# A change to a kernel

A Trainium2 kernel in raw Bass. Each change is traced through the code before it is run; then its result is given, and at the end why.

## The inputs

From the reference program:

~~~python
kernel_name = 'mk_decoder_preln_d1_seqx_r8_0a733c'
~~~

The reference program's inputs, by name, type and shape:

~~~text
x: float32 [32, 64, 512]
ctx_4096: float32 [32, 64, 512]
pos_BxS2: int32 [32, 64]
mask_BxSxS2_ik0: int32 [32, 64, 64]
L0_attn_w_q: float32 [512, 512]
L0_attn_w_k: float32 [512, 512]
L0_attn_w_v: float32 [512, 512]
L0_attn_w_o: float32 [512, 512]
L0_xattn_Wq: float32 [512, 4096]
L0_xattn_Wk: float32 [512, 1024]
L0_xattn_Wv: float32 [512, 1024]
L0_xattn_Wo: float32 [4096, 512]
L0_ffn_gate: float32 [8, 16]
L0_ffn_kernel: float32 [512, 512]
L0_ffn_bias: float32 [512]
L0_ffn_lora_A: float32 [16, 32, 512]
L0_ffn_lora_B: float32 [16, 512, 32]
L0_ffn_lora_A_shared: float32 [32, 512]
L0_ffn_lora_B_shared: float32 [512, 32]
~~~

## The kernel

This version passes the check below. Parts that the changes do not touch are left out, as marked.

~~~python
import numpy as np
import concourse.bass as bass
from concourse import mybir
F32 = mybir.dt.float32
F32R = mybir.dt.float32r
I32 = mybir.dt.int32
ALU = mybir.AluOpType
ACT = mybir.ActivationFunctionType
AX = mybir.AxisListType
P = 128
BATCH, SEQ, HIDDEN = 32, 64, 512
TOKENS = BATCH * SEQ
TILES = TOKENS // P
BLOCK = 512
NB = TOKENS // BLOCK
TPB = BLOCK // P
KC = HIDDEN // P
EPS = 1e-5
H1, D1 = 32, 16
HPG1 = P // D1
G1 = H1 // HPG1
SETS = 2
# ... lines 23 to 28 left out
LB, NLORA, RANK = 8, 16, 32
NPC = P // RANK
NCH = NLORA // NPC
def need(engine, semaphore, value):
    if not isinstance(value, int) or value > 0:
        engine.wait_ge(semaphore, value)
# ... lines 35 to 38 left out
def product3(nc, out, chunks, before=lambda c: None):
# ... lines 40 to 44 left out
        mm = nc.tensor.matmul(out, ll, rh, start=False, stop=(c == last))
# ... lines 46 to 60 left out
    def sb(self, name, shape, dt=F32):
        return self.stack.enter_context(self.nc.sbuf_tensor(self.prefix + name, shape, dt))
    def ps(self, name, shape=(P, 512)):
        return self.stack.enter_context(self.nc.psum_tensor(self.prefix + name, list(shape), F32))
# ... lines 65 to 70 left out
        self.index, self.parts = index, parts
# ... lines 72 to 77 left out
    def finish_vector(self, nc, dve, part=0):
        tiles, first = self.parts[part], self.var_base + self.before(part)
        cols = slice(tiles[0], tiles[-1] + 1)
# ... lines 81 to 88 left out
    def finish_scalar(self, nc, act, part=0):
        cols = slice(self.parts[part][0], self.parts[part][-1] + 1)
# ... lines 91 to 97 left out
        tr = nc.tensor.transpose(out[:, c * P:(c + 1) * P], src[:, c * P:(c + 1) * P], ident[:, :])
# ... lines 99 to 103 left out
class KeysAndValues:
    def __init__(self, nc, m, base, banks, x, norm1, ident, drams, wv1_hi, wv1_lo):
# ... lines 106 to 109 left out
        def sb(name, at, shape, dt=F32):
            return nc.alloc_sbuf_tensor_at("p1_" + name, shape, dt, offset=base + at)
# ... lines 112 to 124 left out
        ps_r, ps_k, ps_v = banks
# ... lines 126 to 136 left out
        part_hi, ready = {w: m.sem(f"p1_part_hi_{w}") for w in "kv"}, {w: m.sem(f"p1_ready_{w}") for w in "kv"}
        c_part, c_ready = m.sem("p1_c_part"), m.sem("p1_c_ready")
        k_done, v_done, k_terms, k_added, v_copied = (m.sem("p1_" + n) for n in ("k_done", "v_done", "k_terms", "k_added", "v_copied"))
        k_stored, v_stored = [m.sem(f"p1_k_stored{i}") for i in range(2)], [m.sem(f"p1_v_stored{i}") for i in range(2)]
        wv1_in, wv1_part, wv1_ready = (m.sem("p1_" + n) for n in ("wv1_in", "wv1_part", "wv1_ready"))
        self.k_stored, self.tables_out, self.v_done, self.c_ready = k_stored, tables_out, v_done, c_ready
# ... lines 143 to 266 left out
        def vector(dve, extra):
# ... lines 268 to 270 left out
            def value_weights_lo(n):
                h, c = n // KC, n % KC
                dve.wait_ge(part_hi["v"], n + 1)
                cols = slice(h * BLOCK, (h + 1) * BLOCK)
                nc.vector.tensor_tensor(w_lo["v"][:, c, cols], raw["v"][:, c, cols], w_hi["v"][:, c, cols], ALU.subtract).then_inc(ready["v"], 1)
            def key_weights_lo(i):
                dve.wait_ge(part_hi["k"], i + 1)
                cols = slice(i * D2, (i + 1) * D2)
                nc.vector.tensor_tensor(w_lo["k"][:, :, cols], raw["k"][:, :, cols], w_hi["k"][:, :, cols], ALU.subtract).then_inc(ready["k"], 1)
# ... lines 280 to 282 left out
            def rotate(b, i):
# ... lines 284 to 288 left out
                rotate_terms(nc, ps_k[i % 2], cos_t[:, ds(b * BLOCK, BLOCK)], sin_t[:, ds(b * BLOCK, BLOCK)], k_out[i % 2], rb[i % 2]).then_inc(k_terms, 1)
            def first():
# ... lines 291 to 315 left out
        def tensor(pe, extra):
            def keys(b, i, before=lambda c: None):
                need(pe, k_terms, b * KVH + i - 1)
                cols = slice(i * D2, (i + 1) * D2)
                product3(nc, ps_k[i % 2][:, :], [(w_hi["k"][:, c, cols], w_lo["k"][:, c, cols], c_hi[b % 2][:, c, :], c_lo[b % 2][:, c, :])
                                                 for c in range(KC)], before).then_inc(k_done, 1)
            def values(b, i):
                need(pe, v_copied, i - TPB + 1 if b == 0 and i < TPB + 2 else b * KVH + i - 1)
                t, h = i % TPB, i // TPB
                tile, cols = slice(t * P, (t + 1) * P), slice(h * BLOCK, (h + 1) * BLOCK)
                product3(nc, values_bank(b, i)[:, :], [(c_hi[b % 2][:, c, tile], c_lo[b % 2][:, c, tile], w_hi["v"][:, c, cols], w_lo["v"][:, c, cols])
                                                 for c in range(KC)]).then_inc(v_done, 1)
            def first_values():
                for c in range(KC):
                    pe.wait_ge(c_ready, c + 1)
                    pe.wait_ge(ready["v"], c + 1)
                    for i in range(TPB):
# ... lines 333 to 336 left out
                        mm = nc.tensor.matmul(out, cl, wh, start=False, stop=(c == KC - 1))
                        if c == KC - 1:
                            mm.then_inc(v_done, 1)
            def first():
# ... lines 341 to 349 left out
                pe.wait_ge(row_in, 16 * TILES)
                for n in range(2 * NB):
                    blk, part = n // 2, n % 2
                    need(pe, row_copied, n - 1)
                    for t in range(TPB):
                        tr = nc.tensor.transpose(ps_r[part][:, t * P:(t + 1) * P], rows(blk * TPB + t)[:, part * D2:(part + 1) * D2], ident[:, :])
                    tr.then_inc(row_turned, 1)
# ... lines 357 to 364 left out
            blocks(first, body)
        self.sync, self.gpsimd, self.scalar, self.vector, self.tensor = sync, gpsimd, scalar, vector, tensor
def self_attention(nc, stack_type, x, norm1, norm2, ident, wv_dram, wq_dram, wk_dram, wo_dram, heads_dram, first_drams):
    with stack_type() as stack:
        m = Memory(nc, stack, "p3_")
# ... lines 370 to 380 stand in the diff
        raw = {w: m.sb(f"raw_{w}", [P, KC, P]) for w in "qk"}
        w_hi = {w: m.sb(f"w{w}_hi", [P, KC, P], F32R) for w in "qk"}
        w_lo = {w: m.sb(f"w{w}_lo", [P, KC, P], F32R) for w in "qk"}
# ... lines 384 to 407 stand in the diff
        part_hi = {w: m.sem(f"part_hi_{w}") for w in "qko"}
        ready = {w: m.sem(f"ready_{w}") for w in "qko"}
        heads_in, zeroed = m.sem("heads_in"), m.sem("zeroed")
        done = {"q": m.sem("q_done"), "k": m.sem("k_done")}
        q_spread, k_spread = m.sem("q_spread"), m.sem("k_spread")
# ... lines 413 to 423 stand in the diff
            return it % NB
        def value_parts(it, r, j):
            g, tiles = group_of(it), slice(block_of(it) * TPB, (block_of(it) + 1) * TPB)
            src = v1[r * SEQ:(r + 1) * SEQ, tiles, g * P:(g + 1) * P].rearrange("p t (c j d) -> p t c j d", j=2, d=D1)
            dst = v_x[it % 2][j * SEQ:(j + 1) * SEQ, :, :, j * D1:(j + 1) * D1].rearrange("p (t r) c d -> p t r c d", r=2)
            return dst[:, :, r, :, :], src[:, :, :, j, :]
        @block.sync
        def _(sp):
            kv.sync(sp)
            sp.dma_start(heads[:, :], heads_dram).then_inc(heads_in, 16)
# ... lines 434 to 440 left out
        def split_hi(act, w, g, after, count):
            need(act, raw_in[w], (g + 1) * 16)
            need(act, after, count)
            dst, src = (wo_hi[:, :], wo_raw[:, :]) if w == "o" else (w_hi[w][:, :, :], raw[w][:, :, :])
            nc.scalar.activation(dst, src, ACT.Copy).then_inc(part_hi[w], 1)
        def split_lo(dve, w, g):
            need(dve, part_hi[w], g + 1)
            if w == "o":
                sub = nc.vector.tensor_tensor(wo_lo[:, :], wo_raw[:, :], wo_hi[:, :], ALU.subtract)
            else:
                sub = nc.vector.tensor_tensor(w_lo[w][:, :, :], raw[w][:, :, :], w_hi[w][:, :, :], ALU.subtract)
            sub.then_inc(ready[w], 1)
        @block.tensor
        def _(pe):
# ... lines 455 to 503 stand in the diff
                need(pe, ready["o"], group_of(it) + 1)
                need(pe, y_added, it * 2 + t // 2)
                product3(nc, ps_y[:, t % 2, :], [(o_hi[:, t * P:(t + 1) * P], o_lo[:, t * P:(t + 1) * P],
                                                  wo_hi[:, :], wo_lo[:, :])]).then_inc(y_done, 1)
            def turn_tile(t):
                need(pe, xn_ready, t + 1)
                need(pe, tile_lo, t - 1)
                for c in range(KC):
                    tr = nc.tensor.transpose(ps_t[t % 2][:, c * P:(c + 1) * P], xn[t % 2][:, c * P:(c + 1) * P], ident[:, :])
                tr.then_inc(transposed, 1)
            def values(t):
# ... lines 515 to 518 left out
                product3(nc, ps_v[t % 2][:, :], [(xt_hi[:, c, tile], xt_lo[:, c, tile], wv_hi[:, c, :], wv_lo[:, c, :])
                                                 for c in range(KC)]).then_inc(v_done, 1)
# ... lines 521 to 525 left out
            for t in range(TILES):
                if 0 < t < TILES - 1:
                    turn_tile(t + 1)
                values(t)
                if t == 8:
                    project("q", 0)
                if t == 9:
                    project("k", 0)
# ... lines 534 to 588 stand in the diff
            def tile_parts_hi(t):
                need(act, transposed, t + 1)
                need(act, kv.wv1_ready, KC)
                nc.scalar.activation(xt_hi[:, :, t * P:(t + 1) * P], ps_t[t % 2].rearrange("p (c n) -> p c n", c=KC), ACT.Copy).then_inc(tile_hi, 1)
            def copy_values(t):
                need(act, v_done, t + 1)
                nc.scalar.activation(v1[:, t, :], ps_v[t % 2][:, :], ACT.Copy).then_inc(v_copied, 1)
            def beside_values(b, i):
                if b == NB - 1 and i == 0:
                    norm1.finish_scalar(nc, act)
                if b == NB - 1 and i == KVH - 1:
                    tile_parts_hi(0)
                    tile_parts_hi(1)
            kv.scalar(act, beside_values)
            for t in range(1, TILES):
                if t > 1:
                    tile_parts_hi(t)
# ... lines 606 to 669 stand in the diff
                need(dve, y_added, it * 2 + pair)
                xs = x[:, first:first + 2, :]
                nc.vector.tensor_tensor(xs, ps_y[:, :, :], xs, ALU.add).then_inc(y_added, 1)
                if group_of(it) == G1 - 1:
                    need(dve, y_added, it * 2 + pair + 1)
                    for t in range(2):
                        norm2.collect(nc, first + t)
            def normalise_tile(t):
                need(dve, transposed, t - 1)
                norm1.apply(nc, xn[t % 2][:, :], t).then_inc(xn_ready, 1)
# ... lines 680 to 689 left out
            kv.vector(dve, beside_values)
            need(dve, kv.tables_out, 16 * 2 * NB)
            need(dve, kv.k_stored[0], 16 * NB * KVH // 2)
            for t in range(TILES):
                if 0 < t < TILES - 1:
                    normalise_tile(t + 1)
# ... lines 696 to 747 stand in the diff
                pool.wait_ge(v_placed, it + 1)
            kv.gpsimd(pool)
            need(pool, kv.v_done, NB * KVH)
            for buffer in v_x:
# ... lines 752 to 764 stand in the diff
        SCALE = 1.0 / float(np.sqrt(np.float32(D2)))
        ITS, H = KVH * NB, HPG2
        PAIR, UT = 2, TPB // 2
        UB = UT * P // SEQ
        SETS = PAIR * UB
        HALVES = 2 * ITS
        base = nc.sbuf_base
# ... lines 772 to 784 left out
        pn = [m.sb(f"pn{i}", [P, SETS, SEQ]) for i in range(2)]
        xn = [pn[i].rearrange("p j k -> p (j k)") for i in range(2)]
        pt_hi, pt_lo = (m.sb(n, [P, UT, H * SEQ], F32R) for n in ("pt_hi", "pt_lo"))
        mx, total, inv = (m.sb(n, [P, SETS]) for n in ("mx", "total", "inv"))
        o_hi, o_lo = (m.sb(n, [P, UT, H, 2, SEQ], F32R) for n in ("o_hi", "o_lo"))
        ps_s, ps_p = m.ps("ps_s"), m.ps("ps_p")
        ps_q, ps_o, ps_y = ([m.ps(f"{n}{i}") for i in range(2)] for n in ("ps_q", "ps_o", "ps_y"))
        ps_t = ps_o
# ... lines 793 to 798 left out
        s_done, s_bound, s_max, s_shifted = m.sem("s_done"), m.sem("s_bound"), m.sem("s_max"), m.sem("s_shifted")
        p_exp, p_sum, p_inv, p_norm, p_turned = (m.sem(n) for n in ("p_exp", "p_sum", "p_inv", "p_norm", "p_turned"))
        pt_part, pt_ready = m.sem("pt_part"), m.sem("pt_ready")
        pv_done, out_hi, out_lo, y_done, y_added = (m.sem(n) for n in ("pv_done", "out_hi", "out_lo", "y_done", "y_added"))
        def projections_over(engine):
            engine.wait_ge(q_done, ITS * H)
            engine.wait_ge(q_terms, ITS * H)
# ... lines 806 to 813 left out
        def _(sp):
# ... lines 815 to 827 left out
            for r in range(2):
                sp.dma_start(bound[r * SEQ:(r + 1) * SEQ, :, :].bitcast(I32), mask_dram).then_inc(mask_in, 16)
# ... lines 830 to 840 left out
        def split_q_hi(act, g, h):
            need(act, raw_in["q"][h % 2], (2 * g + h // 2 + 1) * 16)
            need(act, q_done, (g * NB - 1) * H + h + 1)
            nc.scalar.activation(w_hi["q"][h][:, :], raw["q"][h % 2][:, :], ACT.Copy).then_inc(part_hi["q"], 1)
# ... lines 845 to 847 left out
        def split_o_hi(act, g, h):
            need(act, raw_in["o"][h], (g + 1) * 16)
            need(act, y_done, g * NB * TPB)
            nc.scalar.activation(w_hi["o"][h][:, :], raw["o"][h][:, :], ACT.Copy).then_inc(part_hi["o"], 1)
# ... lines 852 to 855 left out
        def _(pe):
# ... lines 857 to 863 left out
            def scores(n):
# ... lines 865 to 876 left out
                mm.then_inc(s_done, 1)
            def turn(n):
                need(pe, p_norm, n + 1)
                need(pe, pt_ready, n)
                for t in range(UT):
                    for pair in range(PAIR):
                        i = t * PAIR + pair
                        tr = nc.tensor.transpose(ps_p[:, i * P:(i + 1) * P],
                                                 pn[n % 2][:, pair * UB + 2 * t:pair * UB + 2 * t + 2, :].rearrange("p b k -> p (b k)"), ident[:, :])
                tr.then_inc(p_turned, 1)
            def mix(n):
                it, half = n // 2, n % 2
                need(pe, v_ready, it + 1)
                need(pe, pt_ready, n + 1)
                need(pe, out_lo, n)
                for t in range(UT):
                    tile = slice((half * UT + t) * P, (half * UT + t + 1) * P)
                    for i, (v, pt) in enumerate(((v_hi, pt_hi), (v_hi, pt_lo), (v_lo, pt_hi))):
                        for r in range(2):
                            rows = slice(r * SEQ, (r + 1) * SEQ)
                            mm = nc.tensor.matmul(ps_o[r][:, t * H * SEQ:(t + 1) * H * SEQ], v[rows, tile], pt[rows, t, :],
                                                  start=(i == 0), stop=(i == 2))
                mm.then_inc(pv_done, 1)
            def output(n, t):
                if n < 0:
                    return
                need(pe, out_lo, n + 1)
                need(pe, ready["o"], 4 * (n // 2 // NB) + H)
                need(pe, y_added, n * UT + t - 1)
                for h in range(H):
                    oh, ol = (o[:, t, h, :, :].rearrange("p r q -> p (r q)") for o in (o_hi, o_lo))
                    nc.tensor.matmul(ps_y[t][:, :], oh, w_hi["o"][h][:, :], start=(h == 0), stop=False)
                    nc.tensor.matmul(ps_y[t][:, :], oh, w_lo["o"][h][:, :], start=False, stop=False)
                    mm = nc.tensor.matmul(ps_y[t][:, :], ol, w_hi["o"][h][:, :], start=False, stop=(h == H - 1))
                mm.then_inc(y_done, 1)
# ... lines 912 to 980 left out
            def exponentials(n):
                if n >= HALVES:
                    return
                need(act, s_shifted, n + 1)
                need(act, p_norm, n)
                nc.scalar.activation(p[:, :, :], s[:, :, :], ACT.Exp, scale=SCALE).then_inc(p_exp, 1)
# ... lines 987 to 990 left out
            def outputs_hi(n):
                if n < 0:
                    return
                need(act, pv_done, n + 1)
                need(act, y_done, n * UT)
                for r in range(2):
                    nc.scalar.activation(o_hi[:, :, :, r, :], ps_o[r][:, :].rearrange("p (t h q) -> p t h q", t=UT, h=H), ACT.Copy).then_inc(out_hi, 1)
# ... lines 998 to 1066 left out
            def invert(n):
                need(dve, p_exp, n + 1)
                nc.vector.tensor_reduce(total[:, :], p[:, :, :], AX.X, ALU.add).then_inc(p_sum, 1)
                need(dve, p_sum, n + 1)
                need(dve, p_norm, n)
                nc.vector.reciprocal(inv[:, :], total[:, :]).then_inc(p_inv, 1)
# ... lines 1073 to 1083 left out
            def outputs_lo(n):
                if n < 0:
                    return
                for r in range(2):
                    need(dve, out_hi, 2 * n + r + 1)
                    d = nc.vector.tensor_tensor(o_lo[:, :, :, r, :], ps_o[r][:, :].rearrange("p (t h q) -> p t h q", t=UT, h=H),
                                                o_hi[:, :, :, r, :], ALU.subtract)
                d.then_inc(out_lo, 1)
            def add(n, t):
                if n < 0:
                    return
                g, tile = output_of(n)
                need(dve, y_done, n * UT + t + 1)
                nc.vector.tensor_tensor(x[:, tile + t, :], ps_y[t][:, :], x[:, tile + t, :], ALU.add).then_inc(y_added, 1)
                if g == KVH - 1:
                    need(dve, y_added, n * UT + t + 1)
                    norm3.collect(nc, tile + t)
# ... lines 1101 to 1184 left out
            def normalise_p(n):
                need(pool, p_inv, n + 1)
                need(pool, p_turned, n - 1)
                nc.gpsimd.tensor_tensor(pn[n % 2][:, :, :], p[:, :, :], inv[:, :].unsqueeze(2).broadcast_to([P, SETS, SEQ]),
                                        ALU.mult).then_inc(p_norm, 1)
# ... lines 1190 to 1222 left out
class LoraLinear:
    BYTES = 96 * 1024
    def __init__(self, nc, m, base, banks, dead, x, norm3, ident, drams):
        self.nc, self.dead, self.x, self.norm3, self.ident = nc, dead, x, norm3, ident
# ... lines 1227 to 1231 left out
        def sb(name, shape, dt=F32):
            size = 4 * int(np.prod(shape[1:]))
            t = nc.alloc_sbuf_tensor_at("p5_" + name, shape, dt, offset=base + self.used)
            self.used += size
            return t
# ... lines 1237 to 1242 left out
        self.gate, self.eye = sb("gate", [P, NCH, LB]), sb("eye", [P, RANK])
# ... lines 1244 to 1258 left out
        self.ps_a, self.ps_t, self.ps_r, self.ps_y = banks
        self.ps_b = self.ps_a
        self.loads = {n: m.sem("lora_" + n + "_in") for n in ("pick", "la", "lb", "shared", "w")}
        self.zeroed, self.picked, self.w_part, self.w_ready = (m.sem("lora_" + n) for n in ("zeroed", "picked", "w_part", "w_ready"))
# ... lines 1263 to 1268 left out
        self.y_done, self.y_added, self.biased = (m.sem("lora_" + n) for n in ("y_done", "y_added", "biased"))
# ... lines 1270 to 1293 left out
        for part in (*self.b_hi, *self.b_lo):
# ... lines 1295 to 1338 left out
        for part in (self.a_hi, self.a_lo):
            self.nc.vector.memset(part[:, :, :].bitcast(F32), 0.0).then_inc(self.zeroed, 1)
    def picks(self, dve):
        dve.wait_ge(self.loads["pick"], 16 * (NPC + 1))
        for k in range(NCH):
            self.nc.vector.tensor_tensor(self.pick[:, k, :, :], self.gate[:, k, :].unsqueeze(2).broadcast_to([P, LB, RANK]),
                                         self.eye[:, :].unsqueeze(1).broadcast_to([P, LB, RANK]), ALU.mult).then_inc(self.picked, 1)
# ... lines 1346 to 1348 left out
    def shared_parts_lo(self, dve):
        dve.wait_ge(self.zeroed, 6)
# ... lines 1351 to 1379 left out
    def add(self, dve, n):
        for t in self.tiles(n):
            u = t % self.GT
            need(dve, self.y_done, t + 1)
            need(dve, self.biased, t + 1)
            need(dve, self.stored[u], n * 16)
            self.nc.vector.tensor_tensor(self.y[u][:, :], self.ps_y[u][:, :], self.x[:, t, :], ALU.add).then_inc(self.y_added, 1)
    def combine_a(self, pe):
        pe.wait_ge(self.picked, NCH)
        pe.wait_ge(self.loads["la"], 16)
        for c in range(KC):
            need(pe, self.a_copied, c - 1)
            for k in range(NCH):
                mm = self.nc.tensor.matmul(self.ps_a[c % 2][:, 0:LB * RANK], self.la[:, k, c * P:(c + 1) * P],
                                           self.pick[:, k, :, :].rearrange("p b r -> p (b r)"), start=(k == 0), stop=(k == NCH - 1))
            mm.then_inc(self.a_done, 1)
    def combine_b(self, pe):
        pe.wait_ge(self.loads["lb"], 16)
        for half in range(LB // NPC):
            need(pe, self.a_copied, KC - 1 + half)
            for k in range(NCH):
                mm = self.nc.tensor.matmul(self.ps_b[half][:, :], self.pick[:, k, half * NPC:(half + 1) * NPC, :].rearrange("p b r -> p (b r)"),
                                           self.lb[:, k, :], start=(k == 0), stop=(k == NCH - 1))
            mm.then_inc(self.bm_done, 1)
    def turn(self, pe, n):
        for t in self.tiles(n):
            need(pe, self.xn_ready, t + 1)
            need(pe, self.tile_lo, t - 1)
            transpose_chunks(self.nc, self.ps_t[t % self.GT], self.xn[t % self.GT], self.ident).then_inc(self.transposed, 1)
# ... lines 1409 to 1417 left out
    def linear(self, pe, n):
        q = n % 2
        need(pe, self.w_ready, 1)
        for t in self.tiles(n):
# ... lines 1422 to 1433 left out
            self.nc.tensor.matmul(self.ps_y[u][:, :], self.r_lo[:, tile], bh, start=False, stop=True).then_inc(self.y_done, 1)
def decoder_layer(nc, stack_type, x, ctx, pos, mask, wq1, wk1, wv1, wo1, wq2, wk2, wv2, wo2, gate, wf, bias, la, lb, las, lbs,
# ... lines 1436 to 1438 left out
    with stack_type() as stack:
# ... lines 1440 to 1444 left out
        xs, ident = m.sb("x_sb", [P, TILES, HIDDEN]), m.sb("ident", [P, P])
# ... lines 1446 to 1448 left out
        norm1 = Norm(buffers, semaphores, 0, (whole,), 0, 0)
        norm2 = Norm(buffers, semaphores, 1, (whole,), TILES + 1, 1)
        norm3 = Norm(buffers, semaphores, 2, (range(rest), range(rest, TILES)), 2 * (TILES + 1), 2)
        Norm.x = xs
        self_attention(nc, stack_type, xs, norm1, norm2, ident, wv1.rearrange(by_chunk, p=P), wq1.rearrange(by_chunk, p=P),
                       wk1.rearrange(by_chunk, p=P), wo1, heads_c,
                       (x.rearrange(by_tile, p=P), ident_c, pos, table_c, ctx.rearrange(by_chunk, p=P), wk2.rearrange(by_chunk, p=P),
                        wv2.rearrange(by_chunk, p=P), k_scr, v_scr, cos_scr, sin_scr))
        with stack_type() as inner:
            mi = Memory(nc, inner, "b_")
            bound = mi.sb("bound", [P, BATCH, SEQ])
            cross_attention(nc, stack_type, xs, norm2, norm3, bound, ident, mask.rearrange("(b q) k -> q b k", q=SEQ), cos_scr, sin_scr,
                            wq2.rearrange(by_chunk, p=P), wo2, k_scr, v_scr,
                            (gate, eye_c, la.rearrange("(k q) n -> q k n", q=P), lb.rearrange("(k q) n -> q k n", q=P),
                             las.rearrange(by_chunk, p=P), lbs, wf.rearrange(by_chunk, p=P), bias, out.rearrange(by_tile, p=P)))
def rotary_table():
    inv_freq = (np.float32(1.0) / np.power(np.float32(10000.0), np.arange(0, D2, 2, dtype=np.float32) / np.float32(D2))).astype(np.float32)
# ... lines 1466 to 1471 stand in the diff
    from contextlib import ExitStack
    a = {k: np.asarray(v) for k, v in inputs.items()}
    arrays = {
        "x": a["x"].reshape(TOKENS, HIDDEN),
# ... lines 1476 to 1482 stand in the diff
        "la": a["L0_ffn_lora_A"].reshape(NLORA * RANK, HIDDEN),
# ... lines 1484 to 1491 stand in the diff
    nc = bacc.Bacc("TRN2", target_bir_lowering=False, num_devices=1)
    given, args = {}, []
    for name, value in arrays.items():
        value = np.ascontiguousarray(value)
        dt = mybir.dt.uint32 if name == "pos" else mybir.dt.from_np(value.dtype)
        if name == "pos":
            value = value.view(np.uint32)
# ... lines 1499 to 1504 left out
~~~

## The check

Each version is built for the chip and then run in the instruction-level simulator with its race detector on. The run must end, and the outputs must be finite and agree with the reference within bounds. A version can fail by a data race, a semaphore race, a deadlock, NaN or inf, wrong values, a read of memory that it has not written, or a refusal by the build. The simulator fills memory that was never written with NaN and refuses most reads of bytes that still belong to an earlier tile.

## Change 1, to the kernel above

~~~diff
--- before.py
+++ after.py
@@ -370,11 +370,10 @@
         SCALE = 1.0 / float(np.sqrt(np.float32(D1)))
         ITS = G1 * NB
         BB = BLOCK // SEQ
-        UNITS, UB = 2, BB // 2
-        PARTS, PB = 4, BB // 4
-        UNITS_ALL, PARTS_ALL = ITS * UNITS, ITS * PARTS
-        ROWS, SPAN = 2, P // 2
-        COLS, PCOLS = ROWS * UB * SETS, ROWS * PB * SETS
+        ROWS, SPAN = 4, P // 4
+        HALF_ROWS, HALVES = ROWS // 2, 2
+        PARTS, PB = 4, BB // 2
+        COLS = ROWS * BB
         base = nc.sbuf_base
         xt_hi, xt_lo = m.sb("xt_hi", [P, KC, TOKENS], F32R), m.sb("xt_lo", [P, KC, TOKENS], F32R)
         v1 = m.sb("v1", [P, TILES, HIDDEN])
@@ -384,24 +383,26 @@
         wo_raw = m.sb("wo_raw", [P, HIDDEN])
         wo_hi, wo_lo = m.sb("wo_hi", [P, HIDDEN], F32R), m.sb("wo_lo", [P, HIDDEN], F32R)
         q_x = [m.sb(f"q_x{i}", [P, BB, SETS, SEQ]) for i in range(2)]
-        k_x = [m.sb(f"k_x{i}", [P, BB, SETS, SEQ]) for i in range(2)]
+        k_x = [m.sb(f"k_x{i}", [P, BLOCK]) for i in range(2)]
         v_x = [m.sb(f"v_x{i}", [P, BB, HPG1 // 2, 2 * D1]) for i in range(2)]
-        s, p = m.sb("s", [P, COLS, SEQ]), m.sb("p", [P, COLS, SEQ])
-        pn = [m.sb(f"pn{i}", [P, PCOLS, SEQ]) for i in range(2)]
-        pt = [m.sb(f"pt{i}", [P, ROWS * PB, P]) for i in range(2)]
+        s = m.sb("s", [P, ROWS, BB * SEQ])
+        pn = m.sb("pn", [P, HALVES * BB, 2, SEQ])
+        spare = m.sb("spare", [P, 1024])
         assert nc.sbuf_base == base + 154 * 1024
         wv_hi, wv_lo = (m.sb(n, [P, KC, HIDDEN], F32R) for n in ("wv_hi", "wv_lo"))
+        p = nc.alloc_sbuf_tensor_at("p3_p", [P, ROWS, BB * SEQ], F32, offset=base + 154 * 1024)
+        pt = nc.alloc_sbuf_tensor_at("p3_pt", [P, HALVES * BB, P], F32, offset=base + 162 * 1024)
         xn_at = nc.sbuf_base
         o_hi, o_lo = m.sb("o_hi", [P, BLOCK], F32R), m.sb("o_lo", [P, BLOCK], F32R)
         xn = [nc.alloc_sbuf_tensor_at(f"p3_xn{i}", [P, HIDDEN], F32, offset=xn_at + 4 * HIDDEN * i) for i in range(2)]
         assert xn_at == base + 170 * 1024 and nc.sbuf_base == xn_at + 2 * 4 * HIDDEN
         mx, total, inv = (m.sb(n, [P, COLS]) for n in ("mx", "total", "inv"))
-        heads = m.sb("heads", [P, 2 * SETS])
+        heads = m.sb("heads", [P, SETS])
         ps_qk, ps_o = m.ps("ps_qk"), m.ps("ps_o")
-        ps_p = [m.ps(f"ps_p{i}") for i in range(2)]
-        ps_s = m.ps("ps_s", (P, ROWS, UB * SETS * SEQ))
+        ps_s = m.ps("ps_s", (P, ROWS, BB * SEQ))
         ps_y = m.ps("ps_y", (P, 2, HIDDEN))
-        ps_t, ps_v = [ps_y[:, i, :] for i in range(2)], [ps_o, ps_p[0]]
+        ps_t, ps_v = [ps_y[:, i, :] for i in range(2)], [ps_o, ps_qk]
+        ps_p = [ps_qk, ps_o, ps_s[:, 0, :], ps_s[:, 1, :]]
         xn_ready, transposed, tile_hi, tile_lo = (m.sem(n) for n in ("xn_ready", "transposed", "tile_hi", "tile_lo"))
         v_done, v_copied = m.sem("v_done"), m.sem("v_copied")
         raw_in = {w: m.sem(f"raw_in_{w}") for w in "qko"}
@@ -413,11 +414,11 @@
         s_done, s_max, s_shifted = m.sem("s_done"), m.sem("s_max"), m.sem("s_shifted")
         p_exp, p_sum, p_inv, p_norm, p_turned, pt_copied = (m.sem(n) for n in ("p_exp", "p_sum", "p_inv", "p_norm", "p_turned", "pt_copied"))
         v_placed, v_moved, pv_done, out_hi, out_lo, y_done, y_added = (m.sem(n) for n in ("v_placed", "v_moved", "pv_done", "out_hi", "out_lo", "y_done", "y_added"))
-        kv = KeysAndValues(nc, m, base, ([ps_y[:, i, :] for i in range(2)], [ps_s[:, i, :] for i in range(2)], [ps_qk, ps_p[1]]), x, norm1, ident,
+        kv = KeysAndValues(nc, m, base, (ps_t, [ps_s[:, i, :] for i in range(2)], [ps_s[:, i, :] for i in range(2, 4)]), x, norm1, ident,
                            first_drams[:7] + (wv_dram,) + first_drams[7:], wv_hi, wv_lo)
         block = stack.enter_context(nc.Block())
         def projection_bank(w, it):
-            return ps_p[1] if w == "k" and it < 2 else ps_qk
+            return ps_s[:, 2 * it + "qk".index(w), :] if it < 2 else ps_qk
         def group_of(it):
             return it // NB
         def block_of(it):
@@ -455,49 +456,48 @@
             def project(w, it):
                 need(pe, ready[w], group_of(it) + 1)
                 need(pe, tile_lo, min((it + 1) * TPB, TILES))
-                if it < 2:
-                    need(pe, {"q": q_spread, "k": k_spread}[w], it)
-                elif w == "k":
+                if it > 1 and w == "k":
                     need(pe, q_spread, it)
-                else:
-                    need(pe, k_spread, it + 1)
+                    need(pe, v_copied, TILES)
+                elif it > 1:
+                    need(pe, pt_copied, (it - 2) * PARTS + 1)
                 tokens = slice(block_of(it) * BLOCK, (block_of(it) + 1) * BLOCK)
                 product3(nc, projection_bank(w, it)[:, :], [(w_hi[w][:, c, :], w_lo[w][:, c, :], xt_hi[:, c, tokens], xt_lo[:, c, tokens])
                                            for c in range(KC)]).then_inc(done[w], 1)
-            def scores(n):
-                it, first = n // UNITS, n % UNITS * UB
-                need(pe, q_spread, it + 1)
-                need(pe, k_spread, it + 1)
-                need(pe, s_shifted, n)
-                for b in range(UB):
+            def scores(it):
+                need(pe, q_spread, max(it + 1, 2))
+                need(pe, k_spread, max(it + 1, 2))
+                need(pe, s_shifted, it * HALVES)
+                need(pe, pt_copied, (it - 1) * PARTS)
+                for b in range(BB):
                     for r in range(ROWS):
                         rows = slice(r * SPAN, (r + 1) * SPAN)
-                        mm = nc.tensor.matmul(ps_s[:, r, b * SETS * SEQ:(b + 1) * SETS * SEQ],
-                                              q_x[it % 2][rows, first + b, :, :].rearrange("p e q -> p (e q)"),
-                                              k_x[it % 2][rows, first + b, :, :].rearrange("p m k -> p (m k)"), start=True, stop=True)
+                        mm = nc.tensor.matmul(ps_s[:, r, b * SEQ:(b + 1) * SEQ], q_x[it % 2][rows, b, :, :].rearrange("p e q -> p (e q)"),
+                                              k_x[it % 2][rows, b * SEQ:(b + 1) * SEQ], start=True, stop=True)
                 mm.then_inc(s_done, 1)
-            def turn(j):
-                need(pe, p_norm, j + 1)
-                need(pe, pt_copied, j - 1)
-                need(pe, k_spread, 2)
-                need(pe, v_copied, TILES)
-                for i in range(ROWS * PB):
-                    tr = nc.tensor.transpose(ps_p[j % 2][:, i * P:(i + 1) * P], pn[j % 2][:, 2 * i:2 * i + 2, :].rearrange("p m k -> p (m k)"),
-                                             ident[:, :])
-                tr.then_inc(p_turned, 1)
-            def mix(j):
-                it, u = j // PARTS, j % PARTS
-                need(pe, pt_copied, j + 1)
-                if u == 0:
-                    need(pe, v_placed, it + 1)
-                    need(pe, v_moved, it + 1)
-                    need(pe, out_lo, it)
-                for i in range(PB):
-                    b = u * PB + i
+            def turn(it):
+                for u in range(PARTS):
+                    need(pe, p_norm, it * PARTS + u + 1)
+                    if u == 0:
+                        need(pe, k_spread, min(it + 2, ITS))
+                    elif u == 1:
+                        need(pe, out_lo, it)
+                    else:
+                        need(pe, s_shifted, min((it + 1) * HALVES + 1, ITS * HALVES))
+                    for i in range(PB):
+                        tr = nc.tensor.transpose(ps_p[u][:, i * P:(i + 1) * P], pn[:, u * PB + i, :, :].rearrange("p j k -> p (j k)"),
+                                                 ident[:, :])
+                    tr.then_inc(p_turned, 1)
+            def mix(it):
+                need(pe, pt_copied, (it + 1) * PARTS)
+                need(pe, v_placed, it + 1)
+                need(pe, v_moved, it + 1)
+                need(pe, out_lo, it)
+                for b in range(BB):
                     for c in range(HPG1 // 2):
-                        r, e = c // SETS, c % SETS
+                        h, e = c // SETS, c % SETS
                         mm = nc.tensor.matmul(ps_o[c * 2 * D1:(c + 1) * 2 * D1, b * SEQ:(b + 1) * SEQ], v_x[it % 2][:, b, c, :],
-                                              pt[j % 2][:, r * PB + i, e * SEQ:(e + 1) * SEQ], start=True, stop=True)
+                                              pt[:, h * BB + b, e * SEQ:(e + 1) * SEQ], start=True, stop=True)
                 mm.then_inc(pv_done, 1)
             def output(it, t):
                 need(pe, out_lo, it + 1)
@@ -534,55 +534,59 @@
                 if t == 10:
                     project("q", 1)
                 if t == 11:
+                    project("k", 1)
+                if t == 12:
                     scores(0)
-                if t == 12:
-                    project("k", 1)
-                if t == 13:
-                    scores(1)
-            for n in range(UNITS_ALL):
-                it, w = n // UNITS, n % UNITS
-                if n > 0:
-                    mix(2 * n - 2)
-                    mix(2 * n - 1)
-                turn(2 * n)
-                turn(2 * n + 1)
-                if n + 2 < UNITS_ALL:
-                    scores(n + 2)
-                if it + 2 < ITS:
-                    project("kq"[w], it + 2)
-                if it > 0:
-                    output(it - 1, 2 * w)
-                    output(it - 1, 2 * w + 1)
-            mix(PARTS_ALL - 2)
-            mix(PARTS_ALL - 1)
-            for t in range(TPB):
-                output(ITS - 1, t)
+            for it in range(1, ITS + 2):
+                if it < ITS:
+                    scores(it)
+                if it + 1 < ITS:
+                    project("k", it + 1)
+                if it > 1:
+                    output(it - 2, 0)
+                    output(it - 2, 1)
+                if it <= ITS:
+                    turn(it - 1)
+                if it + 1 < ITS:
+                    project("q", it + 1)
+                if it > 1:
+                    output(it - 2, 2)
+                    output(it - 2, 3)
+                if it <= ITS:
+                    mix(it - 1)
         @block.scalar
         def _(act):
             def spread_q(it):
                 need(act, done["q"], it + 1)
-                need(act, s_done, (it - 1) * UNITS)
+                need(act, s_done, it - 1)
                 for e in range(SETS):
                     c = nc.scalar.activation(q_x[it % 2][:, :, e, :], projection_bank("q", it)[:, :].rearrange("p (b q) -> p b q", q=SEQ), ACT.Copy,
                                              scale=heads[:, e:e + 1])
                 c.then_inc(q_spread, 1)
-            def spread_k(it):
+            def copy_k(it):
                 need(act, done["k"], it + 1)
-                need(act, s_done, (it - 1) * UNITS)
-                for j in range(SETS):
-                    c = nc.scalar.activation(k_x[it % 2][:, :, j, :], projection_bank("k", it)[:, :].rearrange("p (b q) -> p b q", q=SEQ), ACT.Copy,
-                                             scale=heads[:, SETS + j:SETS + j + 1])
-                c.then_inc(k_spread, 1)
-            def exponentials(n):
-                need(act, s_shifted, n + 1)
-                need(act, p_norm, n * 2)
-                nc.scalar.activation(p[:, :, :], s[:, :, :], ACT.Exp, scale=SCALE).then_inc(p_exp, 1)
-            def copy_turned(j):
-                need(act, p_turned, j + 1)
-                need(act, pv_done, j - 1)
-                nc.scalar.activation(pt[j % 2].rearrange("p i q -> p (i q)"), ps_p[j % 2][:, :], ACT.Copy).then_inc(pt_copied, 1)
+                need(act, s_done, it - 1)
+                nc.scalar.activation(k_x[it % 2][:, :], projection_bank("k", it)[:, :], ACT.Copy).then_inc(k_spread, 1)
+            def exponentials(it, h):
+                need(act, s_shifted, it * HALVES + h + 1)
+                need(act, p_norm, (it - 1) * PARTS + (h + 1) * HALVES)
+                need(act, v_done, TILES)
+                rows = slice(h * HALF_ROWS, (h + 1) * HALF_ROWS)
+                nc.scalar.activation(p[:, rows, :], s[:, rows, :], ACT.Exp, scale=SCALE).then_inc(p_exp, 1)
+            def copy_turned(it, u):
+                need(act, p_turned, it * PARTS + u + 1)
+                need(act, pv_done, it)
+                nc.scalar.activation(pt[:, u * PB:(u + 1) * PB, :].rearrange("p i q -> p (i q)"), ps_p[u][:, :], ACT.Copy).then_inc(pt_copied, 1)
+            def move_values(it):
+                need(act, pv_done, it - 1)
+                need(act, zeroed, 2)
+                need(act, v_copied, min((it + 1) * TPB, TILES))
+                for r in range(2):
+                    dst, src = value_parts(it, r, 1 - r)
+                    c = nc.scalar.activation(dst, src, ACT.Copy)
+                c.then_inc(v_moved, 1)
             def outputs_hi(it):
-                need(act, pv_done, (it + 1) * PARTS)
+                need(act, pv_done, it + 1)
                 need(act, transposed, TILES)
                 need(act, y_done, it * TPB)
                 nc.scalar.activation(o_hi[:, :], ps_o[:, :], ACT.Copy).then_inc(out_hi, 1)
@@ -606,64 +610,66 @@
                 copy_values(t - 1)
                 if 3 <= t < 6:
                     split_hi(act, "qko"[t - 3], 0, done["q"], 0)
-                if t == 9:
+                if t == 7:
+                    move_values(0)
+                if t == 10:
                     act.wait_ge(heads_in, 16)
                     spread_q(0)
+                    copy_k(0)
                 if t == 11:
-                    spread_k(0)
+                    spread_q(1)
                 if t == 12:
-                    spread_q(1)
-                if t == 14:
-                    exponentials(0)
-                    spread_k(1)
+                    copy_k(1)
             copy_values(TILES - 1)
-            exponentials(1)
-            for n in range(UNITS_ALL):
-                it, w = n // UNITS, n % UNITS
+            exponentials(0, 0)
+            exponentials(0, 1)
+            for it in range(1, ITS + 2):
                 g, b = group_of(it), block_of(it)
-                if w == 0 and it > 0:
-                    outputs_hi(it - 1)
-                copy_turned(2 * n)
-                copy_turned(2 * n + 1)
-                if w == 0 and b == 1 and g > 0:
-                    split_hi(act, "o", g, y_done, (it - 1) * TPB)
-                if n + 2 < UNITS_ALL:
-                    exponentials(n + 2)
-                if it + 2 < ITS:
-                    if w == 0:
-                        spread_k(it + 2)
-                    else:
-                        spread_q(it + 2)
-                if w == 1 and b == NB - 3 and g + 1 < G1:
-                    split_hi(act, "k", g + 1, done["k"], it + 3)
-                if w == 0 and b == NB - 2 and g + 1 < G1:
+                if it > 1:
+                    outputs_hi(it - 2)
+                if b == 2 and 0 < g < G1:
+                    split_hi(act, "o", g, y_done, (it - 2) * TPB)
+                if it < ITS:
+                    move_values(it)
+                if it + 1 < ITS:
+                    copy_k(it + 1)
+                if it < ITS:
+                    exponentials(it, 0)
+                if it <= ITS:
+                    for u in range(3):
+                        copy_turned(it - 1, u)
+                if it < ITS:
+                    exponentials(it, 1)
+                if it <= ITS:
+                    copy_turned(it - 1, 3)
+                if b == NB - 2 and g + 1 < G1:
+                    split_hi(act, "k", g + 1, done["k"], it + 2)
+                if it + 1 < ITS:
+                    spread_q(it + 1)
+                if b == NB - 2 and g + 1 < G1:
                     split_hi(act, "q", g + 1, done["q"], it + 2)
-            outputs_hi(ITS - 1)
         @block.vector
         def _(dve):
-            def shift(n):
-                sc = ps_s.rearrange("p r (j k) -> p (r j) k", k=SEQ)
-                need(dve, s_done, n + 1)
-                nc.vector.tensor_reduce(mx[:, :], sc, AX.X, ALU.max).then_inc(s_max, 1)
+            def half(tensor, h):
+                return tensor[:, h * HALF_ROWS:(h + 1) * HALF_ROWS, :].rearrange("p r (b k) -> p (r b) k", k=SEQ)
+            def shift(it, h):
+                n, cols = it * HALVES + h, slice(h * COLS // HALVES, (h + 1) * COLS // HALVES)
+                need(dve, s_done, it + 1)
+                nc.vector.tensor_reduce(mx[:, cols], half(ps_s, h), AX.X, ALU.max).then_inc(s_max, 1)
                 need(dve, s_max, n + 1)
-                need(dve, p_exp, n)
-                nc.vector.tensor_tensor(s[:, :, :], sc, mx[:, :].unsqueeze(2).broadcast_to([P, COLS, SEQ]),
+                need(dve, p_exp, n - 1)
+                nc.vector.tensor_tensor(half(s, h), half(ps_s, h), mx[:, cols].unsqueeze(2).broadcast_to([P, COLS // HALVES, SEQ]),
                                         ALU.subtract).then_inc(s_shifted, 1)
-            def invert(n):
+            def invert(it, h):
+                n, cols = it * HALVES + h, slice(h * COLS // HALVES, (h + 1) * COLS // HALVES)
                 need(dve, p_exp, n + 1)
-                nc.vector.tensor_reduce(total[:, :], p[:, :, :], AX.X, ALU.add).then_inc(p_sum, 1)
+                nc.vector.tensor_reduce(total[:, cols], half(p, h), AX.X, ALU.add).then_inc(p_sum, 1)
                 need(dve, p_sum, n + 1)
-                need(dve, p_norm, n * 2)
-                nc.vector.reciprocal(inv[:, :], total[:, :]).then_inc(p_inv, 1)
+                need(dve, p_norm, (it - 1) * PARTS + (h + 1) * HALVES)
+                nc.vector.reciprocal(inv[:, cols], total[:, cols]).then_inc(p_inv, 1)
             def outputs_lo(it):
                 need(dve, out_hi, it + 1)
                 nc.vector.tensor_tensor(o_lo[:, :], ps_o[:, :], o_hi[:, :], ALU.subtract).then_inc(out_lo, 1)
-            def move_values(it):
-                need(dve, pv_done, (it - 1) * PARTS)
-                need(dve, v_copied, min((it + 1) * TPB, TILES))
-                for r in range(2):
-                    c = nc.vector.tensor_copy(*value_parts(it, r, 1 - r))
-                c.then_inc(v_moved, 1)
             def add(it, pair):
                 first = block_of(it) * TPB + 2 * pair
                 need(dve, y_done, it * TPB + 2 * pair + 2)
@@ -696,52 +702,45 @@
                 tile_parts_lo(t)
                 if 3 <= t < 6:
                     split_lo(dve, "qko"[t - 3], 0)
-                if t == 6:
-                    dve.wait_ge(zeroed, 2)
-                    move_values(0)
-                if t == 13:
-                    shift(0)
-            shift(1)
-            invert(0)
-            for n in range(UNITS_ALL):
-                it, w = n // UNITS, n % UNITS
+                if t >= TILES - 2:
+                    shift(0, t - TILES + 2)
+            invert(0, 0)
+            invert(0, 1)
+            for it in range(1, ITS + 2):
                 g, b = group_of(it), block_of(it)
-                if w == 0 and it > 1:
-                    add(it - 2, 1)
-                if w == 1 and it > 0:
-                    add(it - 1, 0)
-                if w == 0 and it > 0:
-                    outputs_lo(it - 1)
-                if n + 1 < UNITS_ALL:
-                    invert(n + 1)
-                if w == 0 and b == 1 and g > 0:
+                if it > 2:
+                    add(it - 3, 1)
+                if it > 1:
+                    outputs_lo(it - 2)
+                if b == 2 and 0 < g < G1:
                     split_lo(dve, "o", g)
-                if n + 2 < UNITS_ALL:
-                    shift(n + 2)
-                if w == 1 and it + 1 < ITS:
-                    move_values(it + 1)
-                if w == 1 and b == NB - 3 and g + 1 < G1:
+                if b == NB - 1 and g + 1 < G1:
+                    split_lo(dve, "q", g + 1)
+                if it < ITS:
+                    shift(it, 0)
+                    shift(it, 1)
+                if it > 1:
+                    add(it - 2, 0)
+                if it < ITS:
+                    invert(it, 0)
+                    invert(it, 1)
+                if b == NB - 2 and g + 1 < G1:
                     split_lo(dve, "k", g + 1)
-                if w == 0 and b == NB - 2 and g + 1 < G1:
-                    split_lo(dve, "q", g + 1)
-            add(ITS - 2, 1)
-            outputs_lo(ITS - 1)
-            add(ITS - 1, 0)
             add(ITS - 1, 1)
         @block.gpsimd
         def _(pool):
-            def normalise_p(j):
-                n, h = j // 2, j % 2
-                need(pool, p_inv, n + 1)
-                need(pool, p_turned, j - 1)
-                part = p.rearrange("p (r j) k -> p r j k", r=ROWS)[:, :, h * PB * SETS:(h + 1) * PB * SETS, :]
-                scale = inv.rearrange("p (r j) -> p r j", r=ROWS)[:, :, h * PB * SETS:(h + 1) * PB * SETS]
-                nc.gpsimd.tensor_tensor(pn[j % 2].rearrange("p (r j) k -> p r j k", r=ROWS), part,
-                                        scale.unsqueeze(3).broadcast_to([P, ROWS, PB * SETS, SEQ]), ALU.mult).then_inc(p_norm, 1)
+            def normalise_p(it, u):
+                h, first = u // 2, u % 2 * PB
+                need(pool, p_inv, it * HALVES + h + 1)
+                need(pool, p_turned, (it - 1) * PARTS + u + 1)
+                part = p.rearrange("p r (b k) -> p r b k", k=SEQ)[:, h * HALF_ROWS:(h + 1) * HALF_ROWS, first:first + PB, :]
+                scale = inv.rearrange("p (r b) -> p r b", r=ROWS)[:, h * HALF_ROWS:(h + 1) * HALF_ROWS, first:first + PB]
+                nc.gpsimd.tensor_tensor(pn[:, u * PB:(u + 1) * PB, :, :].rearrange("p b j k -> p j b k"), part,
+                                        scale.unsqueeze(3).broadcast_to([P, HALF_ROWS, PB, SEQ]), ALU.mult).then_inc(p_norm, 1)
             def place_values(it):
-                need(pool, pv_done, (it - 1) * PARTS)
+                need(pool, pv_done, it - 1)
+                need(pool, p_norm, it * PARTS)
                 need(pool, v_copied, min((it + 1) * TPB, TILES))
-                need(pool, p_norm, it * PARTS)
                 for r in range(2):
                     c = nc.gpsimd.tensor_copy(*value_parts(it, r, r))
                 c.then_inc(v_placed, 1)
@@ -752,13 +751,11 @@
                 nc.gpsimd.memset(buffer[:, :, :, :], 0.0).then_inc(zeroed, 1)
             pool.wait_ge(zeroed, 2)
             place_values(0)
-            normalise_p(0)
-            normalise_p(1)
-            for n in range(1, UNITS_ALL):
-                normalise_p(2 * n)
-                normalise_p(2 * n + 1)
-                if n % UNITS == 1 and n // UNITS + 1 < ITS:
-                    place_values(n // UNITS + 1)
+            for it in range(ITS):
+                for u in range(PARTS):
+                    normalise_p(it, u)
+                if it + 1 < ITS:
+                    place_values(it + 1)
 def cross_attention(nc, stack_type, x, norm2, norm3, bound, ident, mask_dram, cos_scr, sin_scr, wq_dram, wo_dram, k_scr, v_scr, linear_drams):
     with stack_type() as stack:
         m = Memory(nc, stack, "p4_")
@@ -1466,6 +1463,8 @@
     angle = np.arange(MAX_POS, dtype=np.float32)[:, None] * inv_freq[None, :]
     cos, sin = np.cos(angle).astype(np.float32), np.sin(angle).astype(np.float32)
     return np.concatenate([cos, cos, sin, -sin], axis=1)
+def by_row_groups(w):
+    return w.reshape(HIDDEN, G1, 2, SETS, 2, D1).transpose(0, 1, 2, 4, 3, 5).reshape(HIDDEN, HIDDEN)
 def kernel(**inputs):
     import concourse.bacc as bacc
     from concourse.bass_utils import run_bass_kernel_spmd
@@ -1476,7 +1475,7 @@
         "ctx": a["ctx_4096"].reshape(TOKENS, HIDDEN).T,
         "pos": a["pos_BxS2"].reshape(TILES, P).T,
         "mask": a["mask_BxSxS2_ik0"].reshape(TOKENS, SEQ),
-        "wq1": a["L0_attn_w_q"].T, "wk1": a["L0_attn_w_k"].T, "wv1": a["L0_attn_w_v"].T, "wo1": a["L0_attn_w_o"].T,
+        "wq1": by_row_groups(a["L0_attn_w_q"].T), "wk1": by_row_groups(a["L0_attn_w_k"].T), "wv1": a["L0_attn_w_v"].T, "wo1": a["L0_attn_w_o"].T,
         "wq2": a["L0_xattn_Wq"], "wk2": a["L0_xattn_Wk"], "wv2": a["L0_xattn_Wv"], "wo2": a["L0_xattn_Wo"],
         "gate": a["L0_ffn_gate"].T.reshape(NCH, NPC, LB).transpose(1, 0, 2),
         "wf": a["L0_ffn_kernel"], "bias": a["L0_ffn_bias"].reshape(1, HIDDEN),
@@ -1484,8 +1483,7 @@
         "lb": a["L0_ffn_lora_B"].transpose(0, 2, 1).reshape(NLORA * RANK, HIDDEN),
         "las": a["L0_ffn_lora_A_shared"].T, "lbs": a["L0_ffn_lora_B_shared"].T,
         "ident_c": np.eye(P, dtype=np.float32),
-        "heads_c": np.repeat(np.tile(np.concatenate([np.repeat(np.eye(SETS, dtype=np.float32), SETS, axis=0),
-                                                     np.tile(np.eye(SETS, dtype=np.float32), (SETS, 1))], axis=1), (2, 1)), D1, axis=0),
+        "heads_c": np.repeat(np.tile(np.eye(SETS, dtype=np.float32), (HPG1 // SETS, 1)), D1, axis=0),
         "eye_c": np.tile(np.eye(RANK, dtype=np.float32), (NPC, 1)),
         "table_c": rotary_table(),
     }
~~~

### Trace

1. The diff in order.
   - Constants: `ROWS, SPAN = 4, 32`, `PARTS, PB = 4, 4`, `COLS = 32`; also `ITS = 16`, `BB = 8`.
   - SBUF: `k_x`, `s` and `pn` change shape and `spare` is new. `p` and `pt` move onto `wv_hi` and `wv_lo`; `heads` is narrower.
   - PSUM: `ps_s` has four banks, `ps_v = [ps_o, ps_qk]`, and `ps_p = [ps_qk, ps_o, ps_s0, ps_s1]`. The phase 1 banks are remapped.
   - PE: `project`, `scores`, `turn`, `mix` and their loop order.
   - ACT: `copy_k`, half-wise `exponentials`, `copy_turned`, `move_values` (from DVE).
   - DVE: `shift` and `invert` by half.
   - Pool: `normalise_p(it, u)`.
   - Host: `by_row_groups` and a new `heads_c`.

2. SBUF sum up to the assert: xt 64K, v1 32K, raw/hi/lo 12K, wo 6K, q_x 8K, k_x 4K, v_x 8K, s 8K, pn 8K, spare 4K, giving 154K. `wv_hi` and `wv_lo` end at 170K, so both asserts hold. `p` (8K) fits 154K to 162K and `pt` (8K) fits 162K to 170K. Growth after that is under 200 bytes; the grand total includes unprinted buffers. PSUM is 1+1+4+2 = 8 banks.

3. Does `p` overwrite `wv_hi` while values still read it? `exponentials` has `need(act, v_done, TILES)`, and the last `values(15)` increments `v_done` to 16. `pt` is written by the same engine after that wait. The alias is closed.

4. Operands. `scores` uses rows `32r:32r+32`, legal row tiles, each writing its own bank `ps_s[:, r]`, so row tiles never share a bank. The skill's PSUM page says that different row tiles are not able to access the same PSUM bank at the same time. `mix` writes partitions `32c`, legal column tiles. `normalise_p` touches only SBUF (`p`, `inv`, `pn`), shapes [128, 2, 4, 64] on all sides.

5. Prelude. `project("q",0)`, `("k",0)`, `("q",1)`, `("k",1)` go to `ps_s` banks 0, 1, 2, 3. `scores(0)` at t=12 waits for `q_spread` 2 and `k_spread` 2, so all four have been copied before it overwrites them. ACT reaches `copy_k(1)` at its t=12, after `tile_parts_hi(12)`, fed by `turn_tile(12)` at PE t=11. There is no cycle. DVE `shift(0,0)` at t=14 needs `s_done` 1, issued at PE t=12. The phase 1 buffer layout and `values_bank` are left out, so nothing is claimed about them.

6. Bank `ps_s` in the loop. `scores(1)` waits `s_shifted` 2. `turn(0)` with u=2,3 writes `ps_s` banks 0,1 after `s_shifted` 3, which is `shift(1,0)`, the reader of rows 0 and 1. `shift(1,1)` reads banks 2 and 3 only. `scores(2)` waits `pt_copied` 4, which covers `copy_turned(0,2)` and `(0,3)`. This bank set is ordered.

7. Bank `ps_o`. `turn(1)` u=1 waits `out_lo` 1, so `ps_o` of `mix(0)` has been read by ACT and DVE. For `turn(0)`, `project("k",2)` already waited `v_copied` 16. `mix(0)` waits `pt_copied` 4. This bank is ordered.

8. Bank `ps_qk`. PE at loop it=1 issues `scores(1)`, then `project("k", 2)`, which writes `ps_qk` and takes `done["k"]` to 3, then `turn(0)`. Its u=0 part writes `ps_p[0]`, the same `ps_qk`. Has the projected k been copied out by then? The waits are `need(pe, p_norm, 1)` and `need(pe, k_spread, min(it + 2, ITS))`, which is 2.
   - `copy_k(0)` makes `k_spread` 1, `copy_k(1)` makes it 2, and `copy_k(2)`, the reader of this projection, makes it 3. A wait for 2 was already met before `scores(0)`.

9. Does `p_norm` 1 imply `copy_k(2)`? `p_norm` 1 follows `p_inv` 1, which follows `p_exp` 1 from `exponentials(0, 0)`. ACT issues that, then `exponentials(0, 1)`, then in loop 1 `move_values(1)` and only then `copy_k(2)`. The chain comes from an ACT instruction before the copy. `scores(1)` waits `s_shifted` 2, and `project("k",2)` waits `q_spread` 2 and `v_copied` 16; all are earlier. Nothing orders the ACT read of `ps_qk` against the transposes.

10. Middle trip, loop it=6. `project("k",7)` fills `ps_qk` and `turn(5)` waits `k_spread` 7, which is `copy_k(6)`; `copy_k(7)` would be 8. `p_norm` 21 depends on `exponentials(5,0)` in ACT loop 5. `scores(6)` waits `pt_copied` 20, from `copy_turned(4,3)`, also ACT loop 5. `output(4,0)` waits `out_lo` 5, whose `outputs_hi(4)` is in ACT loop 6 before `copy_k(7)`. None covers the copy. At loop 14, `turn(13)` waits 15 while `copy_k(15)` makes 16. Only `turn(14)` and `turn(15)`, with a wait for 16, are covered.

11. Other half of the same bank: `project("q", 2)` waits `pt_copied` 1, after `copy_turned(0,0)`; `project("k", 3)` waits `q_spread` 3. Both are exact, so the gap is solely the k copy before part 0 of the turn.

12. Deadlock check. In loop 1 ACT does `exponentials(1,0)` on `s_shifted` 3 and `p_norm` 2, then three copies, then `exponentials(1,1)` on `p_norm` 4. Pool gets `p_inv` 2 from `invert(0,1)`, needing only `p_exp` 2. PE u=2 needs `shift(1,0)`, which needs `p_exp` 1. Weight splits: at loop 2 `split_hi k` waits `done["k"]` 4, issued at PE loop 2; `project("k",4)` comes at PE loop 3. No cycle appears.

13. Weighing. Space, operand legality and progress hold in the printed lines. The fault met is PE transposes into `ps_qk` against the ACT read in `copy_k(it+2)`, unordered from the first `turn` on. The skill's PSUM page counts a TensorE write beside a ScalarE read of one bank as a collision, and an early transpose would also corrupt k. The race detector should report it before any value comparison; wrong values would be the secondary form. The forecast is a data race.

Verdict before the run: it fails with a data race (chance of passing: 4 in 100).

### Result

The version failed with a data race.

~~~text
PsumBankConflict: PSUM bank conflict (core 0): PE WRITE(p3_ps_qk) and the earlier Activation READ(p3_ps_qk) both use PSUM bank 0, partitions 0-31, and nothing orders them: the earlier instruction is Activation instruction #125 and engine PE is only synchronized with Activation instructions through #121.
Prior Instruction I-4221 : ACT Activation wait:S[p3_s_done]>=1 out=[dt.float32@p3_k_x0_set:[[512, 128], [1, 512]]] in=[dt.float32@p3_ps_qk_set:[[512, 128], [1, 512]], 0, 1, 0] func=ActivationFunctionType.Copy  update:S[p3_k_spread]++1
Current Instruction I-1663 :  PE Matmult wait:S[p3_k_spread]>=2 out=[dt.float32@p3_ps_qk_set:[[512, 128], [1, 128]]] in=[dt.float32@ident_set:[[128, 128], [1, 128]], dt.float32@p3_pn_set:[[2048, 128], [1, 128]]] start_tensor_calc=True stop_tensor_calc=True is_transpose=True tile_size=(128, 128) tile_position=(0, 0) 
~~~

## Trying a fix

Step 8 found it. ACT I-4221, waiting `s_done` 1 and writing `p3_k_x0`, is `copy_k(2)`; PE I-1663, waiting `k_spread` 2, is `turn(0)` part 0. Changed line `min(it + 2, ITS)` is one short: that copy needs `min(it + 3, ITS)`. Other printed bank waits count correctly.

~~~diff
--- before.py
+++ after.py
@@ -480,5 +480,5 @@
                     need(pe, p_norm, it * PARTS + u + 1)
                     if u == 0:
-                        need(pe, k_spread, min(it + 2, ITS))
+                        need(pe, k_spread, min(it + 3, ITS))
                     elif u == 1:
                         need(pe, out_lo, it)
~~~

`turn(it)` now follows `copy_k(it + 2)`, and the cap of 16 fits the last two turns. ACT reaches that copy before `copy_turned(it, 0)`; it needs only the k projection, already issued, and earlier scores, so no wait cycle arises. No space is added. The head order in `by_row_groups`, `pn` and `v_x` also agrees. A fault hidden later, or in left-out buffer layouts, remains the main risk; a pass is likely. Chance of passing: 90 in 100.

The patched version passed the check.

The pass confirms that waiting for the newest k copy cures the fault in the simulator, and that neither a deadlock nor a second fault stood behind it; it was not run on a chip. The added order is only what the shared bank needs. What goes is the overlap of part 0's transposes with `copy_k(it + 2)`; the change otherwise stays whole. The printed lines show no other place to mend.

## Why change 1 failed

A write that reuses a bank must be ordered after the last read of what the bank held, here an ACT copy. Before the change no turn wrote `ps_qk`: transposes had the two `ps_p` banks, and the next projection waited for `q_spread` or `k_spread`. The Trainium skill's PSUM page says that a TensorE write overlapping a ScalarE read in one bank and quadrant raises `PSUM_COLLISION` and spoils the read. Early transposes could also replace the k values.

The trace in hindsight. Steps 8 and 9 decided it, and both hold: the wait is one short of `copy_k(2)`, and the `p_norm` chain ends at an earlier ACT instruction. The pass of the patched version settles the doubts of steps 2, 5 and 12 for the simulator: space, the unprinted `values_bank` and phase 1 lines, and progress. The later trips of step 10 were never reported separately, since the first conflict stopped the run; their counts follow from the code.

To carry over. When a PSUM bank gains a second use, find the last reader of the data just put there and compute the semaphore value which that reader itself produces. The new writer must wait for that value, or be ordered after the reader by another chain, as `project("q", 2)` is by `pt_copied`. A wait count must match how far the earlier writer runs ahead: here `project("k", it + 2)` comes before `turn(it)`, and its copy makes `k_spread` `it + 3`.
